# A change to a kernel

A Trainium2 kernel in raw Bass. Each change is traced through the code before it is run; then its result is given, and at the end why.

## The inputs

From the reference program:

~~~python
kernel_name = 'mk_xattn_ffn_d1_seqx_r8_75fbd6'
~~~

The reference program's inputs, by name, type and shape:

~~~text
x: float32 [2, 512, 128]
ctx_1024: float32 [2, 154, 128]
L0_xattn_ln_m_g: float32 [128]
L0_xattn_ln_m_b: float32 [128]
L0_xattn_ln_l_g: float32 [128]
L0_xattn_ln_l_b: float32 [128]
L0_xattn_Wq: float32 [128, 1024]
L0_xattn_Wkv: float32 [128, 2048]
L0_xattn_Wout: float32 [1024, 128]
L0_ffn_Wg: float32 [128, 8]
L0_ffn_W1: float32 [8, 128, 256]
L0_ffn_b1: float32 [8, 256]
L0_ffn_W2: float32 [8, 256, 128]
L0_ffn_b2: float32 [8, 128]
~~~

## The kernel

This version passes the check below. Parts that the changes do not touch are left out, as marked.

~~~python
from contextlib import ExitStack
import concourse.bass as bass
from concourse import mybir
F32 = mybir.dt.float32
F32R = mybir.dt.float32r
ALU = mybir.AluOpType
ACT = mybir.ActivationFunctionType
AX = mybir.AxisListType
P = 128
B, N, D = 2, 512, 128
M = 154
H, HD = 16, 64
PAIRS = H // 2
STEPS = PAIRS * B
J = N + M
JP = J + 2
JH = J // 2
QT = N // P
KT = 6
KP = J // KT
TILES = 2 * QT
CT = 2
CP = M // CT
E, HID, TOPK = 8, 256, 2
HC = HID // P
EPS = 1e-5
SCALE = HD ** -0.5
TURN_A = {n: 2 * n - 3 for n in range(2, TILES)}
PVS = {n: n - 4 for n in range(4, TILES)}
PVS_LATE = {0: KT - 2, 1: KT - 1}
UNITS = {0: "Q", 2: "K0", 4: "K1", 6: "V0", 7: "V1"}
TURN_B = {n: 2 * n - 2 for n in range(1, TILES - 1)}
O_COPY = 2
SPLIT_V = 7
SPLIT_QK = 6
RING = 6
def unit_of(beat, last):
    kind = UNITS.get(beat)
    return None if last and kind and kind[0] in "QK" else kind
def xattn_moe(nc, x, ctx_in, g_m, b_m, g_l, b_l, wq, wkv, wout, wg, w1, b1, w2, b2, out):
    with ExitStack() as stack:
        def sb(name, shape, dt=F32):
            return stack.enter_context(nc.sbuf_tensor(name, shape, dt))
        def ps(name, shape):
            return stack.enter_context(nc.psum_tensor(name, shape, F32))
        def sem(name):
            return stack.enter_context(nc.semaphore(name))
        x_tok = sb("x_tok", [P, B, QT, D])
        ctx_tok = sb("ctx_tok", [CP, B, CT, D])
        rows = sb("rows", [E * HC + 4, P])
        cols = sb("cols", [P, E * HC + 4])
        ident = sb("ident", [P, P])
# ... lines 53 to 55 left out
        moments = sb("moments", [P, B, QT + CT, 2])
        var_eps = sb("var_eps", [P, B, QT + CT])
        rstd = sb("rstd", [P, B, QT + CT])
        normed = sb("normed", [P, B, QT + CT, D])
        kv_t = sb("kv_t", [P, B, JP])
        kv_hi = sb("kv_hi", [P, B, JP], F32R)
        kv_lo = sb("kv_lo", [P, B, JP], F32R)
        wqk_raw = sb("wqk_raw", [P, 2, P])
        wqk_hi = sb("wqk_hi", [P, 2, P], F32R)
        wqk_lo = sb("wqk_lo", [P, 2, P], F32R)
        wv_raw = sb("wv_raw", [P, P])
        wv_hi = sb("wv_hi", [P, P], F32R)
        wv_lo = sb("wv_lo", [P, P], F32R)
        q_st = sb("q_st", [P, B, 2, 2, N], F32R)
        k_pair = sb("k_pair", [P, 2, JP], F32R)
        k_st = sb("k_st", [P, B, 2, JP], F32R)
# ... lines 72 to 78 left out
        wout_sb = sb("wout_sb", [P, PAIRS, D])
        w1_sb = sb("w1_sb", [P, E, HID])
        w1_hi = sb("w1_hi", [P, E, HID], F32R)
        w1_lo = sb("w1_lo", [P, E, HID], F32R)
        w2_sb = sb("w2_sb", [P, E * HC, D])
        wg_sb = sb("wg_sb", [P, E])
        b2_sb = sb("b2_sb", [E, D])
# ... lines 86 to 100 left out
        slots = ps("slots", [P, 2, 2, N])
        turned = ps("turned", [P, 2, N])
        proj = ps("proj", [P, N])
        o_ps = ps("o_ps", [P, N])
        hid_ps = slots[:, :, :, :].rearrange("p a b n -> p (a b) n")
        x_in = [sem(f"x_in{b}") for b in range(B)]
        ctx_loaded = sem("ctx_loaded")
        rows_loaded = sem("rows_loaded")
        wqk_loaded = sem("wqk_loaded")
        wv_loaded = sem("wv_loaded")
        w1_loaded = sem("w1_loaded")
        tail_loaded = sem("tail_loaded")
        consts = sem("consts")
        cols_turned = sem("cols_turned")
        cols_ready = sem("cols_ready")
        setup_p = sem("setup_p")
        setup_v = sem("setup_v")
        var_ready = sem("var_ready")
        rstd_ready = sem("rstd_ready")
        normed_ready = sem("normed_ready")
        norm_turned = sem("norm_turned")
        kv_ready = sem("kv_ready")
        kv_hi_ready = sem("kv_hi_ready")
        kv_lo_ready = sem("kv_lo_ready")
        wqk_hi_ready = sem("wqk_hi_ready")
        wqk_split = sem("wqk_split")
        wv_hi_ready = sem("wv_hi_ready")
        wv_split = sem("wv_split")
# ... lines 129 to 135 left out
        prob_done = sem("prob_done")
        q_hi_done = sem("q_hi_done")
        q_lo_done = sem("q_lo_done")
        q_doubled = sem("q_doubled")
        k_hi_done = sem("k_hi_done")
        k_lo_done = sem("k_lo_done")
        k_stacked = sem("k_stacked")
        v_copied = sem("v_copied")
        turn_ready = sem("turn_ready")
        even_copied = sem("even_copied")
# ... lines 146 to 171 left out
        wq_pair = wq.rearrange("d (r c) -> d r c", c=P)
        wkv_pair = wkv.rearrange("d (r c) -> d r c", c=P)
        def in_step(run):
            def for_engine(eng):
                for b in range(B):
                    run(0, b, b, b, False)
                with eng.Fori(1, PAIRS - 1) as pair:
                    for b in range(B):
                        run(pair, b, 2 * pair + b, B, False)
                for b in range(B):
                    run(PAIRS - 1, b, 2 * (PAIRS - 1) + b, B, b == B - 1)
            return for_engine
        @block.sync
        def _(sp):
            for b in range(B):
                sp.dma_start(x_tok[:, b], x[b].rearrange("(t p) d -> p t d", p=P)).then_inc(x_in[b], 16)
                if b == 0:
                    sp.dma_start(ctx_tok[:, :, :, :].rearrange("p b t d -> p (b t) d"),
                                 ctx_in.rearrange("b (t p) d -> p (b t) d", p=CP)).then_inc(ctx_loaded, 16)
            sp.dma_start(wv_raw[:, :], wkv_pair[:, PAIRS]).then_inc(wv_loaded, 16)
            def load_qk(pair):
                sp.wait_ge(wqk_split, pair)
                sp.dma_start(wqk_raw[:, 0], wq_pair[:, bass.ds(pair, 1)]).then_inc(wqk_loaded, 16)
                sp.dma_start(wqk_raw[:, 1], wkv_pair[:, bass.ds(pair, 1)]).then_inc(wqk_loaded, 16)
            def load_v(pair):
                sp.wait_ge(wv_split, pair)
                sp.dma_start(wv_raw[:, :], wkv_pair[:, bass.ds(pair + PAIRS, 1)]).then_inc(wv_loaded, 16)
            def spread(b, step):
                sp.wait_ge(q_lo_done, 2 * (step + 1))
                for h in range(2):
                    own, other = slice(h * HD, (h + 1) * HD), slice((1 - h) * HD, (2 - h) * HD)
                    sp.dma_start(q_st[other, b, h].bitcast(F32), q_st[own, b, h].bitcast(F32)) \
                      .then_inc(q_doubled, 16)
                sp.wait_ge(k_lo_done, 2 * (step + 1))
                for h in range(2):
                    for part in range(2):
                        sp.dma_start(k_st[part * HD:(part + 1) * HD, b, h, :].bitcast(F32),
                                     k_pair[h * HD:(h + 1) * HD, part, :].bitcast(F32)).then_inc(k_stacked, 16)
            spread(0, 0)
            load_qk(1)
            spread(1, 1)
            load_v(1)
            with sp.Fori(1, PAIRS - 1) as pair:
                spread(0, 2 * pair)
                load_qk(pair + 1)
                spread(1, 2 * pair + 1)
                load_v(pair + 1)
            spread(0, STEPS - 2)
            spread(1, STEPS - 1)
            for b in range(B):
                sp.wait_ge(acc_v, QT * E * (b + 1))
                sp.dma_start(out[b].rearrange("(t p) d -> p t d", p=P), acc[:, b]).then_inc(stored, 16)
            sp.wait_ge(stored, 16 * B)
        @block.tensor
        def _(pe):
            def three(out_ap, st_hi, st_lo, mv_hi, mv_lo):
                pe.matmul(out_ap, st_hi, mv_hi, start=True, stop=False)
                pe.matmul(out_ap, st_hi, mv_lo, start=False, stop=False)
                return pe.matmul(out_ap, st_lo, mv_hi, start=False, stop=True)
            def scores(b, step, n, first):
                h, t, slot = n // QT, n % QT, n % 2
                if n < 2:
                    if first:
                        pe.wait_ge(exp_done, TILES * (step - 1) + n + 7)
                else:
                    pe.wait_ge(exp_done, TILES * step + n - 1)
                if n == 0:
                    pe.wait_ge(q_doubled, 32 * (step + 1))
                    pe.wait_ge(k_stacked, 64 * (step + 1))
                for part in range(2):
                    for half in range(2):
                        mm = pe.matmul(slots[:, slot, half, 0:JH + 1], q_st[:, b, h, part, t * P:(t + 1) * P],
                                       k_st[:, b, h, half * JH:half * JH + JH + 1],
                                       start=(part == 0), stop=(part == 1))
                mm.then_inc(scores_ready, 1)
            def project_q(b):
                three(proj[:, :], wqk_hi[:, 0, :], wqk_lo[:, 0, :], kv_hi[:, b, 0:N], kv_lo[:, b, 0:N]) \
                    .then_inc(q_ready, 1)
            def project_k(b, half):
                at = slice(half * JP // 2, (half + 1) * JP // 2)
                three(proj[:, 0:JP // 2], wqk_hi[:, 1, :], wqk_lo[:, 1, :], kv_hi[:, b, at], kv_lo[:, b, at]) \
                    .then_inc(k_ready, 1)
            def project_v(b, half):
                for k in range(KT // 2):
                    kt = half * KT // 2 + k
                    at = slice(kt * KP, (kt + 1) * KP)
                    mm = three(proj[0:KP, k * P:(k + 1) * P], kv_hi[:, b, at], kv_lo[:, b, at],
                               wv_hi[:, :], wv_lo[:, :])
                mm.then_inc(v_ready, 1)
            def project(pair, b, step, first, last, kind):
                if kind == "Q":
                    if first == 0 and b == 0:
                        pe.wait_ge(k_lo_done, 2)
                        pe.wait_ge(kv_lo_ready, 2)
                    else:
                        pe.wait_ge(v_copied, 2 * step)
                    pe.wait_ge(wqk_split, pair + b + 1)
                    project_q(1 - b)
                elif kind == "K0":
                    pe.wait_ge(q_lo_done, 2 * (step + 2))
                    project_k(1 - b, 0)
                elif kind == "K1":
                    pe.wait_ge(k_lo_done, 2 * (step + 2) - 1)
                    project_k(1 - b, 1)
                elif kind == "V0":
                    if last:
                        pe.wait_ge(v_copied, 2 * step)
                    else:
                        pe.wait_ge(k_lo_done, 2 * (step + 2))
                    pe.wait_ge(wv_split, pair + 1)
                    project_v(b, 0)
                else:
                    pe.wait_ge(v_copied, 2 * step + 1)
                    project_v(b, 1)
            def turn(b, of, i, no_earlier=False):
                kt, h = i // 2, i % 2
                if i < 2:
                    pe.wait_ge(prob_done, TILES * of + QT * (h + 1))
                g = i - 2
                if g >= 0 or not no_earlier:
                    pe.wait_ge(even_copied if g % 2 == 0 else odd_copied, 6 * of + g // 2 + 1)
                for t in range(QT):
                    mm = pe.transpose(turned[0:KP, i % 2, t * P:(t + 1) * P],
                                      probs[:, b, h * QT + t, kt * KP:(kt + 1) * KP], ident[:, :])
                mm.then_inc(turn_ready, 1)
            def pv(b, of, kt, no_earlier=False):
                if kt == 0:
                    pe.wait_ge(v_copied, 2 * (of + 1))
# ... lines 300 to 303 left out
                for h in range(2):
                    mm = pe.matmul(o_ps[h * HD:(h + 1) * HD, :], v_sb[0:KP, b, kt, h * HD:(h + 1) * HD],
                                   ring[0:KP, (2 * kt + h) % RING, :], start=(kt == 0), stop=(kt == KT - 1))
                mm.then_inc(pv_done, 1)
            pe.wait_ge(consts, 1)
            pe.wait_ge(rows_loaded, 16 * 5)
            pe.transpose(o_ps[:, 0:E * HC + 4], rows[:, :], ident[0:E * HC + 4, 0:E * HC + 4]) \
              .then_inc(cols_turned, 1)
            for b in range(B):
                pe.wait_ge(normed_ready, (QT + CT) * (b + 1))
                if b == 1:
                    pe.wait_ge(kv_ready, 3)
                for t in range(QT):
                    pe.transpose(turned[:, 0, t * P:(t + 1) * P], normed[:, b, t, :], ident[:, :])
                for t in range(CT):
                    mm = pe.transpose(turned[:, 1, t * CP:(t + 1) * CP], normed[0:CP, b, QT + t, :],
                                      ident[0:CP, 0:CP])
                mm.then_inc(norm_turned, 1)
                if b == 0:
                    pe.wait_ge(kv_lo_ready, 1)
                    pe.wait_ge(wqk_split, 1)
                    project_q(0)
                    pe.wait_ge(q_lo_done, 2)
                    project_k(0, 0)
                    pe.wait_ge(k_lo_done, 1)
                    project_k(0, 1)
            pe.wait_ge(kv_ready, 5)
            def run(pair, b, step, first, last):
                for n in range(TILES):
                    scores(b, step, n, first)
                    if first >= 1 and n in TURN_A:
                        turn(1 - b, step - 1, TURN_A[n], no_earlier=(first == 1))
                    if n in PVS_LATE and first >= 2:
                        pv(b, step - 2, PVS_LATE[n])
                    if first >= 1 and n in PVS:
                        pv(1 - b, step - 1, PVS[n], no_earlier=(first == 1))
                    if unit_of(n, last):
                        project(pair, b, step, first, last, unit_of(n, last))
                    if first >= 1 and n in TURN_B:
                        turn(1 - b, step - 1, TURN_B[n], no_earlier=(first == 1))
            in_step(run)(pe)
            def out_project(b, bank):
                for t in range(QT):
                    for r in range(PAIRS):
                        mm = pe.matmul(bank[:, t * P:(t + 1) * P], o_t[:, b, r, t * P:(t + 1) * P],
                                       wout_sb[:, r, :], start=(r == 0), stop=(r == PAIRS - 1))
                mm.then_inc(out_proj, 1)
            def turn_x2(b):
                pe.wait_ge(normed_ready, B * (QT + CT) + QT * (b + 1))
                if b:
                    pe.wait_ge(acc_ready, 1)
                for t in range(QT):
                    mm = pe.transpose(proj[:, t * P:(t + 1) * P], normed[:, b, t, :], ident[:, :])
                mm.then_inc(x2_turned, 1)
            def logits(b):
                pe.wait_ge(x2_copied, b + 1)
                pe.wait_ge(o_copied, STEPS) if b == 0 else pe.wait_ge(score_copied, 1)
                for t in range(QT):
                    mm = pe.matmul(o_ps[:, t * E:(t + 1) * E], kv_t[:, b, t * P:(t + 1) * P], wg_sb[:, :],
                                   start=True, stop=True)
                mm.then_inc(logits_ready, 1)
            def bias_term(b):
                pe.wait_ge(score_ready, b + 1)
                for t in range(QT):
                    mm = pe.transpose(o_ps[0:E, t * P:(t + 1) * P], score[:, b, t, :], ident[:, :])
                mm.then_inc(score_turned, 1)
                pe.wait_ge(score_copied, b + 1)
                pe.wait_ge(x2_lo, b + 1)
                for t in range(QT):
                    mm = pe.matmul(proj[:, t * P:(t + 1) * P], score_t[:, b, t * P:(t + 1) * P],
                                   b2_sb[:, :], start=True, stop=True)
                mm.then_inc(bias_ready, 1)
            def hidden(g):
                b, e = g // E, g % E
# ... lines 378 to 388 left out
            def expert_out(g):
                e = g % E
                if g >= 2:
                    pe.wait_ge(acc_v, QT * (g - 1))
                elif g == 0:
                    pe.wait_ge(odd_copied, 6 * STEPS)
                pe.wait_ge(relu_done, HC * (g + 1))
                for t in range(QT):
                    for c in range(HC):
                        mm = pe.matmul(turned[:, g % 2, t * P:(t + 1) * P],
                                       ring[:, (g * HC + c) % RING, t * P:(t + 1) * P],
                                       w2_sb[:, e * HC + c, :], start=(c == 0), stop=(c == HC - 1))
                mm.then_inc(y_ready, 1)
# ... lines 402 to 426 left out
            expert_out(B * E - 1)
        @block.scalar
        def _(act):
            act.dma_start(rows[0:E * HC, :], b1.rearrange("e (c p) -> (e c) p", p=P)).then_inc(rows_loaded, 16)
            for n, v in enumerate([g_l, b_l, g_m, b_m]):
                act.dma_start(rows[E * HC + n:E * HC + n + 1, :], v.rearrange("(a d) -> a d", a=1)) \
                   .then_inc(rows_loaded, 16)
            act.dma_start(wqk_raw[:, 0], wq_pair[:, 0]).then_inc(wqk_loaded, 16)
            act.dma_start(wqk_raw[:, 1], wkv_pair[:, 0]).then_inc(wqk_loaded, 16)
            act.dma_start(w1_sb[:, :, :], w1.rearrange("e d h -> d e h")).then_inc(w1_loaded, 16)
            act.dma_start(wout_sb[:, :, :], wout.rearrange("(r p) d -> p r d", p=P)).then_inc(tail_loaded, 16)
            act.dma_start(w2_sb[:, :, :], w2.rearrange("e (c p) d -> p (e c) d", p=P)).then_inc(tail_loaded, 16)
            act.dma_start(wg_sb[:, :], wg).then_inc(tail_loaded, 16)
            act.dma_start(b2_sb[:, :], b2).then_inc(tail_loaded, 16)
            def split_qk(n):
                act.wait_ge(wqk_loaded, 32 * (n + 1))
                act.copy(wqk_hi[:, :, :], wqk_raw[:, :, :]).then_inc(wqk_hi_ready, 1)
            def split_v(n):
                act.wait_ge(wv_loaded, 16 * (n + 1))
                act.copy(wv_hi[:, :], wv_raw[:, :]).then_inc(wv_hi_ready, 1)
            def q_high(b, step):
                act.wait_ge(q_ready, step + 1)
                for h in range(2):
                    own = slice(h * HD, (h + 1) * HD)
                    act.activation(q_st[own, b, h, 0, :], proj[own, :], ACT.Copy, scale=SCALE) \
                       .then_inc(q_hi_done, 1)
            def k_high(step, half, none_before=False):
                act.wait_ge(k_ready, 2 * step + half + 1)
                if half == 0 and not none_before:
                    act.wait_ge(k_stacked, 64 * step)
                at = slice(half * JP // 2, (half + 1) * JP // 2)
                act.copy(k_pair[:, 0, at], proj[:, 0:JP // 2]).then_inc(k_hi_done, 1)
            def copy_v(b, step, half):
                act.wait_ge(v_ready, 2 * step + half + 1)
                kts = slice(half * KT // 2, (half + 1) * KT // 2)
                act.copy(v_sb[0:KP, b, kts].rearrange("p k c -> p (k c)"), proj[0:KP, 0:KT // 2 * P]) \
                   .then_inc(v_copied, 1)
            def copy_turned(of, i, no_earlier):
                act.wait_ge(turn_ready, 2 * KT * of + i + 1)
                if not (no_earlier and i < RING):
                    act.wait_ge(pv_done, KT * of + (i - RING) // 2 + 1)
                act.copy(ring[0:KP, i % RING, :], turned[0:KP, i % 2, :]).then_inc(even_copied, 1)
            act.wait_ge(cols_turned, 1)
            act.copy(cols[:, :], o_ps[:, 0:E * HC + 4]).then_inc(cols_ready, 1)
            split_qk(0)
            split_v(0)
            act.wait_ge(kv_ready, 3)
            act.copy(kv_hi[:, 0, :], kv_t[:, 0, :]).then_inc(kv_hi_ready, 1)
            q_high(0, 0)
            k_high(0, 0, none_before=True)
            k_high(0, 1)
            act.wait_ge(kv_ready, 5)
            act.copy(kv_hi[:, 1, :], kv_t[:, 1, :]).then_inc(kv_hi_ready, 1)
            def run(pair, b, step, first, last):
                for n in range(TILES):
                    kind = unit_of(n, last)
                    act.wait_ge(max_done, TILES * step + n + 1)
                    act.activation(probs[:, b, n, :].rearrange("p (a n) -> p a n", a=2),
                                   slots[:, n % 2, :, 0:JH], ACT.Exp, bias=neg_max[:, b, n:n + 1],
                                   accum_out=sums[:, b, n:n + 1]).then_inc(exp_done, 1)
                    if kind == "Q":
                        q_high(1 - b, step + 1)
                    elif kind and kind[0] == "K":
                        k_high(step + 1, int(kind[1]))
                    elif kind:
                        copy_v(b, step, int(kind[1]))
                    if first >= 1 and n in TURN_B:
                        copy_turned(step - 1, TURN_B[n], first == 1)
                    if b == 1 and n == SPLIT_V and not last:
                        act.wait_ge(v_ready, 2 * (step + 1))
                        split_v(pair + 1)
                    if b == 0 and n == SPLIT_QK and not (first == B and isinstance(pair, int)):
                        act.wait_ge(k_ready, 2 * (step + 2))
                        split_qk(pair + 1)
# ... lines 501 to 503 left out
            def gate_exp_of(b):
                act.wait_ge(gate_sub, b + 1)
                act.activation(g_exp[:, b], g_sub[:, b], ACT.Exp).then_inc(gate_exp, 1)
            def copy_x2(b):
                act.wait_ge(x2_turned, b + 1)
                act.copy(kv_t[:, b, 0:N], proj[:, :]).then_inc(x2_copied, 1)
                act.copy(kv_hi[:, b, 0:N], proj[:, :]).then_inc(x2_hi, 1)
            def relu(n):
                act.wait_ge(hid_ready, n + 1)
                if n >= RING:
                    act.wait_ge(y_ready, (n - RING) // HC + 1)
                act.activation(ring[:, n % RING, :], hid_ps[:, n % 4, :], ACT.Relu,
                               bias=cols[:, n % (E * HC):n % (E * HC) + 1]).then_inc(relu_done, 1)
            def copy_scores(b):
                act.wait_ge(score_turned, b + 1)
                act.copy(score_t[:, b, :], o_ps[0:E, :]).then_inc(score_copied, 1)
# ... lines 520 to 532 left out
        def _(dve):
            own = [0]
            def chained(op):
                op.then_inc(setup_v, 1)
                own[0] += 1
                dve.wait_ge(setup_v, own[0])
            def moments_of(b, tiles):
                for n, tile in tiles:
                    ins = dve.bn_stats(stats[0:tile.shape[0], b, n, :], tile)
                chained(ins)
                for n, tile in tiles:
                    ins = dve.bn_aggr(moments[0:tile.shape[0], b, n, :], stats[0:tile.shape[0], b, n, :])
                chained(ins)
            def apply_norm(b, tiles):
                for n, tile in tiles:
                    r = tile.shape[0]
                    dve.tensor_scalar(normed[0:r, b, n, :], tile, moments[0:r, b, n, 0:1],
                                      rstd[0:r, b, n:n + 1], ALU.subtract, ALU.mult).then_inc(normed_ready, 1)
            def q_low(b, step):
                for h in range(2):
                    own = slice(h * HD, (h + 1) * HD)
                    dve.wait_ge(q_hi_done, 2 * step + h + 1)
                    dve.scalar_tensor_tensor(q_st[own, b, h, 1, :], proj[own, :], SCALE,
                                             q_st[own, b, h, 0, :].bitcast(F32), ALU.mult, ALU.subtract) \
                       .then_inc(q_lo_done, 1)
            def k_low(step, half, none_before=False):
                dve.wait_ge(k_hi_done, 2 * step + half + 1)
                if half == 0 and not none_before:
                    dve.wait_ge(k_stacked, 64 * step)
                at = slice(half * JP // 2, (half + 1) * JP // 2)
                dve.tensor_tensor(k_pair[:, 1, at], proj[:, 0:JP // 2], k_pair[:, 0, at].bitcast(F32),
                                  ALU.subtract).then_inc(k_lo_done, 1)
            chained(dve.memset(moments[:, :, :, :], 1.0))
            dve.memset(kv_t[:, :, J:JP], 0.0).then_inc(kv_ready, 1)
            for b in range(B):
                if b == 0:
                    pass
                dve.wait_ge(x_in[b], 16)
                dve.wait_ge(ctx_loaded, 16)
                tiles = [(t, x_tok[:, b, t, :]) for t in range(QT)] + \
                        [(QT + t, ctx_tok[:, b, t, :]) for t in range(CT)]
                moments_of(b, tiles)
                dve.tensor_scalar(var_eps[:, b, 0:QT], moments[:, b, 0:QT, 1], 1.0 + EPS, EPS * EPS,
                                  ALU.mult, ALU.add).then_inc(var_ready, 1)
                dve.tensor_scalar(var_eps[:, b, QT:QT + CT], moments[:, b, QT:QT + CT, 1], EPS, None,
                                  ALU.add).then_inc(var_ready, 1)
                if b == 0:
                    dve.wait_ge(wqk_hi_ready, 1)
                    dve.tensor_tensor(wqk_lo[:, :, :], wqk_raw[:, :, :], wqk_hi[:, :, :].bitcast(F32),
                                      ALU.subtract).then_inc(wqk_split, 1)
                    dve.wait_ge(wv_hi_ready, 1)
                    dve.tensor_tensor(wv_lo[:, :], wv_raw[:, :], wv_hi[:, :].bitcast(F32),
                                      ALU.subtract).then_inc(wv_split, 1)
                dve.wait_ge(rstd_ready, b + 1)
                apply_norm(b, tiles)
                dve.wait_ge(norm_turned, b + 1)
                if b == 0:
                    dve.wait_ge(cols_ready, 1)
                g = E * HC
                dve.tensor_scalar(kv_t[:, b, 0:N], turned[:, 0, :], cols[:, g:g + 1], cols[:, g + 1:g + 2],
                                  ALU.mult, ALU.add).then_inc(kv_ready, 1)
                dve.tensor_scalar(kv_t[:, b, N:J], turned[:, 1, 0:M], cols[:, g + 2:g + 3],
                                  cols[:, g + 3:g + 4], ALU.mult, ALU.add).then_inc(kv_ready, 1)
                dve.wait_ge(kv_hi_ready, b + 1)
                dve.tensor_tensor(kv_lo[:, b, :], kv_t[:, b, :], kv_hi[:, b, :].bitcast(F32), ALU.subtract) \
                   .then_inc(kv_lo_ready, 1)
                if b == 0:
                    q_low(0, 0)
                    k_low(0, 0, none_before=True)
                    k_low(0, 1)
            def copy_turned(of, i, no_earlier):
                dve.wait_ge(turn_ready, 2 * KT * of + i + 1)
                if not (no_earlier and i < RING):
                    dve.wait_ge(pv_done, KT * of + (i - RING) // 2 + 1)
                dve.tensor_copy(ring[0:KP, i % RING, :], turned[0:KP, i % 2, :]).then_inc(odd_copied, 1)
            def reciprocal(b, step, n):
                dve.wait_ge(exp_done, TILES * step + n + 1)
                dve.reciprocal(recips[:, b, n:n + 1], sums[:, b, n:n + 1]).then_inc(recip_done, 1)
            def copy_output(b, of, pair):
                dve.wait_ge(pv_done, KT * (of + 1))
                if isinstance(pair, int):
                    to = o_t[:, b, pair, :]
                else:
                    to = o_t[:, b, bass.ds(pair, 1), :].rearrange("p a n -> p (a n)")
                dve.tensor_copy(to, o_ps[:, :]).then_inc(o_copied, 1)
            def run(pair, b, step, first, last):
                for n in range(TILES):
                    kind = unit_of(n, last)
                    dve.wait_ge(scores_ready, TILES * step + n + 1)
                    dve.tensor_reduce(neg_max[:, b, n:n + 1], slots[:, n % 2, :, 0:JH], AX.XY, ALU.max,
                                      negate=True).then_inc(max_done, 1)
                    if first >= 1 and n in TURN_A:
                        copy_turned(step - 1, TURN_A[n], first == 1)
                    if n >= 1:
                        reciprocal(b, step, n - 1)
                    elif first >= 1:
                        reciprocal(1 - b, step - 1, TILES - 1)
                    before = unit_of(n - 1, last)
                    if before == "Q":
                        q_low(1 - b, step + 1)
                    elif before and before[0] == "K":
                        k_low(step + 1, int(before[1]))
                    if n == O_COPY and first >= 2:
                        copy_output(b, step - 2, pair - 1)
                    if b == 1 and n == SPLIT_V and not last:
                        dve.wait_ge(wv_hi_ready, pair + 2)
                        dve.tensor_tensor(wv_lo[:, :], wv_raw[:, :], wv_hi[:, :].bitcast(F32),
                                          ALU.subtract).then_inc(wv_split, 1)
                    if b == 0 and n == SPLIT_QK and not (first == B and isinstance(pair, int)):
                        dve.wait_ge(wqk_hi_ready, pair + 2)
                        dve.tensor_tensor(wqk_lo[:, :, :], wqk_raw[:, :, :], wqk_hi[:, :, :].bitcast(F32),
                                          ALU.subtract).then_inc(wqk_split, 1)
            in_step(run)(dve)
            reciprocal(1, STEPS - 1, TILES - 1)
            copy_output(0, STEPS - 2, PAIRS - 1)
            def x1_and_moments(b, bank):
                dve.wait_ge(out_proj, b + 1)
                dve.tensor_tensor(acc[:, b].rearrange("p t d -> p (t d)"), bank,
                                  x_tok[:, b].rearrange("p t d -> p (t d)"), ALU.add).then_inc(x1_ready, 1)
                dve.wait_ge(x1_ready, b + 1)
                moments_of(b, [(t, acc[:, b, t, :]) for t in range(QT)])
                dve.tensor_scalar(var_eps[:, b, 0:QT], moments[:, b, 0:QT, 1], EPS, None, ALU.add) \
                   .then_inc(var_ready, 1)
            def norm_x1(b):
                dve.wait_ge(rstd_ready, B + b + 1)
                apply_norm(b, [(t, acc[:, b, t, :]) for t in range(QT)])
            def split_x2(b):
                dve.wait_ge(x2_hi, b + 1)
                dve.tensor_tensor(kv_lo[:, b, 0:N], proj[:, :], kv_hi[:, b, 0:N].bitcast(F32),
                                  ALU.subtract).then_inc(x2_lo, 1)
            def gate_start(b):
                dve.wait_ge(logits_ready, b + 1)
                lg = o_ps[:, 0:QT * E].rearrange("p (t e) -> p t e", e=E)
                chained(dve.tensor_reduce(g_neg[:, b, :], lg, AX.X, ALU.max))
                dve.tensor_tensor(g_sub[:, b], lg, g_neg[:, b, :].unsqueeze(2).to_broadcast([P, QT, E]),
                                  ALU.subtract).then_inc(gate_sub, 1)
# ... lines 669 to 691 left out
            def add_bias(b):
                dve.wait_ge(bias_ready, b + 1)
                dve.tensor_tensor(acc[:, b].rearrange("p t d -> p (t d)"), proj[:, :],
                                  acc[:, b].rearrange("p t d -> p (t d)"), ALU.add).then_inc(acc_ready, 1)
                dve.wait_ge(acc_ready, b + 1)
# ... lines 697 to 727 left out
        def _(pool):
            ones = pool.memset(ident[:, :], 0.0)
            ones.then_inc(setup_p, 1)
            pool.memset(earlier[:, :, :], 1.0).then_inc(setup_p, 1)
            pool.memset(half_power[:, :], -0.5).then_inc(setup_p, 1)
            pool.wait_ge(setup_p, 3)
            pool.affine_select(out=ident[:, :], in_=ident[:, :], compare_op=ALU.not_equal, fill=1.0,
                               base=0, pattern=[[-1, P]], channel_multiplier=1).then_inc(consts, 1)
            pool.affine_select(out=earlier[:, :, :], in_=earlier[:, :, :], compare_op=ALU.is_ge, fill=0.0,
                               base=-1, pattern=[[1, E], [-1, E]], channel_multiplier=0).then_inc(consts, 1)
            for b in range(B):
                pool.wait_ge(var_ready, 2 * (b + 1))
                pool.tensor_tensor(rstd[:, b, :], var_eps[:, b, :], half_power[:, :], ALU.pow) \
                    .then_inc(rstd_ready, 1)
            def run(pair, b, step, first, last):
                for n in range(TILES):
                    pool.wait_ge(recip_done, TILES * step + n + 1)
                    pool.tensor_tensor(probs[:, b, n, :], probs[:, b, n, :],
                                       recips[:, b, n:n + 1].to_broadcast([P, J]), ALU.mult) \
                        .then_inc(prob_done, 1)
            in_step(run)(pool)
            def split_w1(e):
                pool.tensor_copy(w1_hi[:, e, :], w1_sb[:, e, :]).then_inc(w1_hi_ready, 1)
                pool.wait_ge(w1_hi_ready, e + 1)
                pool.tensor_tensor(w1_lo[:, e, :], w1_sb[:, e, :], w1_hi[:, e, :].bitcast(F32), ALU.subtract) \
                    .then_inc(w1_split, 1)
            def scale_of(b):
                pool.wait_ge(var_ready, 2 * B + b + 1)
                pool.tensor_tensor(rstd[:, b, 0:QT], var_eps[:, b, 0:QT], half_power[:, 0:QT], ALU.pow) \
                    .then_inc(rstd_ready, 1)
            pool.wait_ge(w1_loaded, 16)
            for e in range(5):
                split_w1(e)
            scale_of(0)
            for e in range(5, E):
                split_w1(e)
            scale_of(1)
_INS = ['x', 'ctx_1024', 'L0_xattn_ln_m_g', 'L0_xattn_ln_m_b', 'L0_xattn_ln_l_g', 'L0_xattn_ln_l_b',
        'L0_xattn_Wq', 'L0_xattn_Wkv', 'L0_xattn_Wout', 'L0_ffn_Wg', 'L0_ffn_W1', 'L0_ffn_b1',
        'L0_ffn_W2', 'L0_ffn_b2']
def kernel(**inputs):
# ... lines 769 to 774 left out
    for name in _INS:
        a = _np.ascontiguousarray(inputs[name])
        arrays[f"in_{name}"] = a
        args.append(nc.dram_tensor(f"in_{name}", a.shape, _mybir.dt.from_np(a.dtype), kind="ExternalInput").ap())
    out = nc.dram_tensor("out_0", (B, N, D), _mybir.dt.float32, kind="ExternalOutput").ap()
# ... lines 780 to 783 left out
~~~

## The check

Each version is built for the chip and then run in the instruction-level simulator with its race detector on. The run must end, and the outputs must be finite and agree with the reference within bounds. A version can fail by a data race, a semaphore race, a deadlock, NaN or inf, wrong values, a read of memory that it has not written, or a refusal by the build. The simulator fills memory that was never written with NaN and refuses most reads of bytes that still belong to an earlier tile.

## Change 1, to the kernel above

~~~diff
--- before.py
+++ after.py
@@ -102,6 +102,7 @@
         turned = ps("turned", [P, 2, N])
         proj = ps("proj", [P, N])
         o_ps = ps("o_ps", [P, N])
+        first_k = [slots[:, 0, half, :] for half in range(2)]
         hid_ps = slots[:, :, :, :].rearrange("p a b n -> p (a b) n")
         x_in = [sem(f"x_in{b}") for b in range(B)]
         ctx_loaded = sem("ctx_loaded")
@@ -118,6 +119,7 @@
         var_ready = sem("var_ready")
         rstd_ready = sem("rstd_ready")
         normed_ready = sem("normed_ready")
+        normed1_ready = sem("normed1_ready")
         norm_turned = sem("norm_turned")
         kv_ready = sem("kv_ready")
         kv_hi_ready = sem("kv_hi_ready")
@@ -188,6 +190,7 @@
                 if b == 0:
                     sp.dma_start(ctx_tok[:, :, :, :].rearrange("p b t d -> p (b t) d"),
                                  ctx_in.rearrange("b (t p) d -> p (b t) d", p=CP)).then_inc(ctx_loaded, 16)
+            sp.dma_start(rows[0:E * HC, :], b1.rearrange("e (c p) -> (e c) p", p=P)).then_inc(rows_loaded, 16)
             sp.dma_start(wv_raw[:, :], wkv_pair[:, PAIRS]).then_inc(wv_loaded, 16)
             def load_qk(pair):
                 sp.wait_ge(wqk_split, pair)
@@ -196,19 +199,29 @@
             def load_v(pair):
                 sp.wait_ge(wv_split, pair)
                 sp.dma_start(wv_raw[:, :], wkv_pair[:, bass.ds(pair + PAIRS, 1)]).then_inc(wv_loaded, 16)
-            def spread(b, step):
+            def spread_q(b, step):
                 sp.wait_ge(q_lo_done, 2 * (step + 1))
                 for h in range(2):
                     own, other = slice(h * HD, (h + 1) * HD), slice((1 - h) * HD, (2 - h) * HD)
                     sp.dma_start(q_st[other, b, h].bitcast(F32), q_st[own, b, h].bitcast(F32)) \
                       .then_inc(q_doubled, 16)
+            def spread_k(b, step):
                 sp.wait_ge(k_lo_done, 2 * (step + 1))
                 for h in range(2):
                     for part in range(2):
                         sp.dma_start(k_st[part * HD:(part + 1) * HD, b, h, :].bitcast(F32),
                                      k_pair[h * HD:(h + 1) * HD, part, :].bitcast(F32)).then_inc(k_stacked, 16)
-            spread(0, 0)
+            def spread(b, step):
+                spread_q(b, step)
+                spread_k(b, step)
+            spread_k(0, 0)
+            spread_q(0, 0)
             load_qk(1)
+            sp.dma_start(w1_sb[:, :, :], w1.rearrange("e d h -> d e h")).then_inc(w1_loaded, 16)
+            sp.dma_start(wout_sb[:, :, :], wout.rearrange("(r p) d -> p r d", p=P)).then_inc(tail_loaded, 16)
+            sp.dma_start(w2_sb[:, :, :], w2.rearrange("e (c p) d -> p (e c) d", p=P)).then_inc(tail_loaded, 16)
+            sp.dma_start(wg_sb[:, :], wg).then_inc(tail_loaded, 16)
+            sp.dma_start(b2_sb[:, :], b2).then_inc(tail_loaded, 16)
             spread(1, 1)
             load_v(1)
             with sp.Fori(1, PAIRS - 1) as pair:
@@ -235,6 +248,8 @@
                         pe.wait_ge(exp_done, TILES * (step - 1) + n + 7)
                 else:
                     pe.wait_ge(exp_done, TILES * step + n - 1)
+                if n == 1 and not first:
+                    pe.wait_ge(kv_lo_ready, 2 * B)
                 if n == 0:
                     pe.wait_ge(q_doubled, 32 * (step + 1))
                     pe.wait_ge(k_stacked, 64 * (step + 1))
@@ -247,9 +262,9 @@
             def project_q(b):
                 three(proj[:, :], wqk_hi[:, 0, :], wqk_lo[:, 0, :], kv_hi[:, b, 0:N], kv_lo[:, b, 0:N]) \
                     .then_inc(q_ready, 1)
-            def project_k(b, half):
+            def project_k(b, half, bank=proj):
                 at = slice(half * JP // 2, (half + 1) * JP // 2)
-                three(proj[:, 0:JP // 2], wqk_hi[:, 1, :], wqk_lo[:, 1, :], kv_hi[:, b, at], kv_lo[:, b, at]) \
+                three(bank[:, 0:JP // 2], wqk_hi[:, 1, :], wqk_lo[:, 1, :], kv_hi[:, b, at], kv_lo[:, b, at]) \
                     .then_inc(k_ready, 1)
             def project_v(b, half):
                 for k in range(KT // 2):
@@ -261,8 +276,7 @@
             def project(pair, b, step, first, last, kind):
                 if kind == "Q":
                     if first == 0 and b == 0:
-                        pe.wait_ge(k_lo_done, 2)
-                        pe.wait_ge(kv_lo_ready, 2)
+                        pe.wait_ge(q_lo_done, 2)
                     else:
                         pe.wait_ge(v_copied, 2 * step)
                     pe.wait_ge(wqk_split, pair + b + 1)
@@ -309,25 +323,23 @@
             pe.wait_ge(rows_loaded, 16 * 5)
             pe.transpose(o_ps[:, 0:E * HC + 4], rows[:, :], ident[0:E * HC + 4, 0:E * HC + 4]) \
               .then_inc(cols_turned, 1)
-            for b in range(B):
-                pe.wait_ge(normed_ready, (QT + CT) * (b + 1))
-                if b == 1:
-                    pe.wait_ge(kv_ready, 3)
-                for t in range(QT):
-                    pe.transpose(turned[:, 0, t * P:(t + 1) * P], normed[:, b, t, :], ident[:, :])
+            def turn_inputs(b, bank):
+                for t in range(QT):
+                    pe.transpose(bank[:, 0, t * P:(t + 1) * P], normed[:, b, t, :], ident[:, :])
                 for t in range(CT):
-                    mm = pe.transpose(turned[:, 1, t * CP:(t + 1) * CP], normed[0:CP, b, QT + t, :],
+                    mm = pe.transpose(bank[:, 1, t * CP:(t + 1) * CP], normed[0:CP, b, QT + t, :],
                                       ident[0:CP, 0:CP])
                 mm.then_inc(norm_turned, 1)
-                if b == 0:
-                    pe.wait_ge(kv_lo_ready, 1)
-                    pe.wait_ge(wqk_split, 1)
-                    project_q(0)
-                    pe.wait_ge(q_lo_done, 2)
-                    project_k(0, 0)
-                    pe.wait_ge(k_lo_done, 1)
-                    project_k(0, 1)
-            pe.wait_ge(kv_ready, 5)
+            pe.wait_ge(normed_ready, QT + CT)
+            turn_inputs(0, turned)
+            pe.wait_ge(kv_lo_ready, 1)
+            pe.wait_ge(wqk_split, 1)
+            project_k(0, 0, first_k[0])
+            project_q(0)
+            pe.wait_ge(kv_lo_ready, 2)
+            project_k(0, 1, first_k[1])
+            pe.wait_ge(normed1_ready, QT + CT)
+            turn_inputs(1, slots[:, 1])
             def run(pair, b, step, first, last):
                 for n in range(TILES):
                     scores(b, step, n, first)
@@ -349,7 +361,7 @@
                                        wout_sb[:, r, :], start=(r == 0), stop=(r == PAIRS - 1))
                 mm.then_inc(out_proj, 1)
             def turn_x2(b):
-                pe.wait_ge(normed_ready, B * (QT + CT) + QT * (b + 1))
+                pe.wait_ge(normed_ready, QT + CT + QT * (b + 1))
                 if b:
                     pe.wait_ge(acc_ready, 1)
                 for t in range(QT):
@@ -427,17 +439,11 @@
             expert_out(B * E - 1)
         @block.scalar
         def _(act):
-            act.dma_start(rows[0:E * HC, :], b1.rearrange("e (c p) -> (e c) p", p=P)).then_inc(rows_loaded, 16)
+            act.dma_start(wqk_raw[:, 1], wkv_pair[:, 0]).then_inc(wqk_loaded, 16)
+            act.dma_start(wqk_raw[:, 0], wq_pair[:, 0]).then_inc(wqk_loaded, 16)
             for n, v in enumerate([g_l, b_l, g_m, b_m]):
                 act.dma_start(rows[E * HC + n:E * HC + n + 1, :], v.rearrange("(a d) -> a d", a=1)) \
                    .then_inc(rows_loaded, 16)
-            act.dma_start(wqk_raw[:, 0], wq_pair[:, 0]).then_inc(wqk_loaded, 16)
-            act.dma_start(wqk_raw[:, 1], wkv_pair[:, 0]).then_inc(wqk_loaded, 16)
-            act.dma_start(w1_sb[:, :, :], w1.rearrange("e d h -> d e h")).then_inc(w1_loaded, 16)
-            act.dma_start(wout_sb[:, :, :], wout.rearrange("(r p) d -> p r d", p=P)).then_inc(tail_loaded, 16)
-            act.dma_start(w2_sb[:, :, :], w2.rearrange("e (c p) d -> p (e c) d", p=P)).then_inc(tail_loaded, 16)
-            act.dma_start(wg_sb[:, :], wg).then_inc(tail_loaded, 16)
-            act.dma_start(b2_sb[:, :], b2).then_inc(tail_loaded, 16)
             def split_qk(n):
                 act.wait_ge(wqk_loaded, 32 * (n + 1))
                 act.copy(wqk_hi[:, :, :], wqk_raw[:, :, :]).then_inc(wqk_hi_ready, 1)
@@ -450,12 +456,12 @@
                     own = slice(h * HD, (h + 1) * HD)
                     act.activation(q_st[own, b, h, 0, :], proj[own, :], ACT.Copy, scale=SCALE) \
                        .then_inc(q_hi_done, 1)
-            def k_high(step, half, none_before=False):
+            def k_high(step, half, none_before=False, bank=proj):
                 act.wait_ge(k_ready, 2 * step + half + 1)
                 if half == 0 and not none_before:
                     act.wait_ge(k_stacked, 64 * step)
                 at = slice(half * JP // 2, (half + 1) * JP // 2)
-                act.copy(k_pair[:, 0, at], proj[:, 0:JP // 2]).then_inc(k_hi_done, 1)
+                act.copy(k_pair[:, 0, at], bank[:, 0:JP // 2]).then_inc(k_hi_done, 1)
             def copy_v(b, step, half):
                 act.wait_ge(v_ready, 2 * step + half + 1)
                 kts = slice(half * KT // 2, (half + 1) * KT // 2)
@@ -470,13 +476,15 @@
             act.copy(cols[:, :], o_ps[:, 0:E * HC + 4]).then_inc(cols_ready, 1)
             split_qk(0)
             split_v(0)
-            act.wait_ge(kv_ready, 3)
-            act.copy(kv_hi[:, 0, :], kv_t[:, 0, :]).then_inc(kv_hi_ready, 1)
+            def inputs_high(b):
+                for i, at in enumerate([slice(0, N), slice(N, JP)]):
+                    act.wait_ge(kv_ready, 2 * b + i + 2)
+                    act.copy(kv_hi[:, b, at], kv_t[:, b, at]).then_inc(kv_hi_ready, 1)
+            inputs_high(0)
+            k_high(0, 0, none_before=True, bank=first_k[0])
             q_high(0, 0)
-            k_high(0, 0, none_before=True)
-            k_high(0, 1)
-            act.wait_ge(kv_ready, 5)
-            act.copy(kv_hi[:, 1, :], kv_t[:, 1, :]).then_inc(kv_hi_ready, 1)
+            k_high(0, 1, bank=first_k[1])
+            inputs_high(1)
             def run(pair, b, step, first, last):
                 for n in range(TILES):
                     kind = unit_of(n, last)
@@ -555,51 +563,51 @@
                     dve.scalar_tensor_tensor(q_st[own, b, h, 1, :], proj[own, :], SCALE,
                                              q_st[own, b, h, 0, :].bitcast(F32), ALU.mult, ALU.subtract) \
                        .then_inc(q_lo_done, 1)
-            def k_low(step, half, none_before=False):
+            def k_low(step, half, none_before=False, bank=proj):
                 dve.wait_ge(k_hi_done, 2 * step + half + 1)
                 if half == 0 and not none_before:
                     dve.wait_ge(k_stacked, 64 * step)
                 at = slice(half * JP // 2, (half + 1) * JP // 2)
-                dve.tensor_tensor(k_pair[:, 1, at], proj[:, 0:JP // 2], k_pair[:, 0, at].bitcast(F32),
+                dve.tensor_tensor(k_pair[:, 1, at], bank[:, 0:JP // 2], k_pair[:, 0, at].bitcast(F32),
                                   ALU.subtract).then_inc(k_lo_done, 1)
             chained(dve.memset(moments[:, :, :, :], 1.0))
             dve.memset(kv_t[:, :, J:JP], 0.0).then_inc(kv_ready, 1)
+            def input_tiles(b):
+                return [(t, x_tok[:, b, t, :]) for t in range(QT)] + \
+                       [(QT + t, ctx_tok[:, b, t, :]) for t in range(CT)]
             for b in range(B):
-                if b == 0:
-                    pass
                 dve.wait_ge(x_in[b], 16)
                 dve.wait_ge(ctx_loaded, 16)
-                tiles = [(t, x_tok[:, b, t, :]) for t in range(QT)] + \
-                        [(QT + t, ctx_tok[:, b, t, :]) for t in range(CT)]
-                moments_of(b, tiles)
+                moments_of(b, input_tiles(b))
                 dve.tensor_scalar(var_eps[:, b, 0:QT], moments[:, b, 0:QT, 1], 1.0 + EPS, EPS * EPS,
                                   ALU.mult, ALU.add).then_inc(var_ready, 1)
                 dve.tensor_scalar(var_eps[:, b, QT:QT + CT], moments[:, b, QT:QT + CT, 1], EPS, None,
                                   ALU.add).then_inc(var_ready, 1)
-                if b == 0:
-                    dve.wait_ge(wqk_hi_ready, 1)
-                    dve.tensor_tensor(wqk_lo[:, :, :], wqk_raw[:, :, :], wqk_hi[:, :, :].bitcast(F32),
-                                      ALU.subtract).then_inc(wqk_split, 1)
-                    dve.wait_ge(wv_hi_ready, 1)
-                    dve.tensor_tensor(wv_lo[:, :], wv_raw[:, :], wv_hi[:, :].bitcast(F32),
-                                      ALU.subtract).then_inc(wv_split, 1)
-                dve.wait_ge(rstd_ready, b + 1)
-                apply_norm(b, tiles)
+            dve.wait_ge(rstd_ready, 1)
+            apply_norm(0, input_tiles(0))
+            dve.wait_ge(wqk_hi_ready, 1)
+            dve.tensor_tensor(wqk_lo[:, :, :], wqk_raw[:, :, :], wqk_hi[:, :, :].bitcast(F32),
+                              ALU.subtract).then_inc(wqk_split, 1)
+            dve.wait_ge(wv_hi_ready, 1)
+            dve.tensor_tensor(wv_lo[:, :], wv_raw[:, :], wv_hi[:, :].bitcast(F32),
+                              ALU.subtract).then_inc(wv_split, 1)
+            def inputs_low(b, bank):
                 dve.wait_ge(norm_turned, b + 1)
-                if b == 0:
-                    dve.wait_ge(cols_ready, 1)
                 g = E * HC
-                dve.tensor_scalar(kv_t[:, b, 0:N], turned[:, 0, :], cols[:, g:g + 1], cols[:, g + 1:g + 2],
+                dve.tensor_scalar(kv_t[:, b, 0:N], bank[:, 0, :], cols[:, g:g + 1], cols[:, g + 1:g + 2],
                                   ALU.mult, ALU.add).then_inc(kv_ready, 1)
-                dve.tensor_scalar(kv_t[:, b, N:J], turned[:, 1, 0:M], cols[:, g + 2:g + 3],
+                dve.tensor_scalar(kv_t[:, b, N:J], bank[:, 1, 0:M], cols[:, g + 2:g + 3],
                                   cols[:, g + 3:g + 4], ALU.mult, ALU.add).then_inc(kv_ready, 1)
-                dve.wait_ge(kv_hi_ready, b + 1)
-                dve.tensor_tensor(kv_lo[:, b, :], kv_t[:, b, :], kv_hi[:, b, :].bitcast(F32), ALU.subtract) \
-                   .then_inc(kv_lo_ready, 1)
-                if b == 0:
-                    q_low(0, 0)
-                    k_low(0, 0, none_before=True)
-                    k_low(0, 1)
+                for i, at in enumerate([slice(0, N), slice(N, JP)]):
+                    dve.wait_ge(kv_hi_ready, 2 * b + i + 1)
+                    dve.tensor_tensor(kv_lo[:, b, at], kv_t[:, b, at], kv_hi[:, b, at].bitcast(F32),
+                                      ALU.subtract).then_inc(kv_lo_ready, 1)
+            dve.wait_ge(cols_ready, 1)
+            inputs_low(0, turned)
+            k_low(0, 0, none_before=True, bank=first_k[0])
+            q_low(0, 0)
+            k_low(0, 1, bank=first_k[1])
+            inputs_low(1, slots[:, 1])
             def copy_turned(of, i, no_earlier):
                 dve.wait_ge(turn_ready, 2 * KT * of + i + 1)
                 if not (no_earlier and i < RING):
@@ -739,6 +747,12 @@
                 pool.wait_ge(var_ready, 2 * (b + 1))
                 pool.tensor_tensor(rstd[:, b, :], var_eps[:, b, :], half_power[:, :], ALU.pow) \
                     .then_inc(rstd_ready, 1)
+            pool.wait_ge(rstd_ready, B)
+            for n in range(QT + CT):
+                tile = x_tok[:, 1, n, :] if n < QT else ctx_tok[:, 1, n - QT, :]
+                r = tile.shape[0]
+                pool.tensor_scalar(normed[0:r, 1, n, :], tile, moments[0:r, 1, n, 0:1],
+                                   rstd[0:r, 1, n:n + 1], ALU.subtract, ALU.mult).then_inc(normed1_ready, 1)
             def run(pair, b, step, first, last):
                 for n in range(TILES):
                     pool.wait_ge(recip_done, TILES * step + n + 1)
~~~

### Trace

**1. Hunks in order.**
- `first_k` names `slots[:, 0, half, :]`; `normed1_ready` is new.
- SP: gains the `b1` load into `rows`; `spread` is split into `spread_q`/`spread_k`, with K first at step 0; the w1, wout, w2, wg and b2 loads move here from Activation.
- PE `scores`: `kv_lo_ready >= 2*B` at `n == 1 and not first`. `project_k` takes a bank.
- PE `project` "Q", first case: `k_lo_done >= 2` and `kv_lo_ready >= 2` go; `q_lo_done >= 2` comes.
- PE prologue: K half 0, Q, K half 1, then `turn_inputs(1, slots[:, 1])`; `kv_ready` waits of 3 and 5 go. `turn_x2` count changes.
- Activation: wqk loads first; `k_high` takes a bank; `kv_hi` is made in two column pieces per batch.
- DVE: both moments first, norm of batch 0 only, weight splits, then `inputs_low` in two pieces; `k_low` takes a bank.
- Pool: `normed[:, 1]` from six `tensor_scalar` instructions.

**2. Load counts.** `rows_loaded` gets 16 from SP and 64 from Activation; PE waits for `16 * 5` = 80, the full total, so mixed issuing engines do no harm. `wqk_loaded` reaches 32 before `split_qk(0)`, and `load_qk(1)` waits `wqk_split >= 1`, which follows both reads of `wqk_raw`. The w1 and tail loads keep their semaphores and totals.

**3. Banks of the prologue.** Each `[P, N]` fp32 piece is 2 KiB, one bank: slots take 0 to 3, turned 4 and 5, proj 6, o_ps 7. JP = 668, so a K half is 334 columns and fits. K half 0 goes to bank 0, K half 1 to bank 1, Q to proj, batch-1 transposes to banks 2 and 3. Activation reads bank 0 after `k_ready >= 1` and DVE after `k_hi_done >= 1`. For Q, both readers use proj together only on different 64-partition halves; the Trainium skill's PSUM page says different quadrants of one bank do not collide.

**4. Does the first score tile overwrite bank 0 or 1 too early?** `scores(0, 0, 0, 0)` waits `k_stacked >= 64`. The four K DMAs follow `k_lo_done >= 2`, which follows DVE's reads of both banks, themselves behind Activation's reads. These banks are safe.

**5. Banks 2 and 3.** `scores` at n = 1 writes `slots[:, 1]`, which DVE reads in `inputs_low(1, slots[:, 1])`. For b = 0 `first` is 0, so PE waits `kv_lo_ready >= 4`. That is the last increment of `inputs_low(1)`, after both bank reads, so the write at n = 1 is ordered.

**6. Column pieces.** `kv_ready`: memset 1, batch 0 gives 2 and 3, batch 1 gives 4 and 5; `inputs_high` waits for 2, 3, then 4, 5. `kv_hi_ready` waits are 1, 2, 3, 4. `kv_lo_ready` becomes 1 for batch 0 columns 0:512, 2 for 512:668, 3 for batch 1 columns 0:512, 4 for the rest. `project_k(0, 0)` reads 0:334 after 1; `project_q(0)` reads 0:512 after 1; `project_k(0, 1)` reads 334:668 after 2. Each batch-0 read has its count.

**7. Pool's norm.** Pool has passed `var_ready >= 4`, so `moments[:, 1]` is finished, and `rstd_ready >= 2` covers its own power results. The operands are all in SBUF. PE waits `normed1_ready >= 6`. DVE's `normed_ready` now totals 6 before the tail, then 10 and 14, matching `QT + CT + QT * (b + 1)`.

**8. Who orders the first read of batch 1's K/V inputs?** At step 0, n = 0, PE runs `scores(b, step, n, first)` and then `project(...)` in the same beat, since `UNITS` has `0: "Q"`. The waits there are `q_lo_done >= 2` and `wqk_split >= 0 + 0 + 1`. Then `project_q(1 - b)` is `project_q(1)`, reading `kv_hi[:, 1, 0:N]` and `kv_lo[:, 1, 0:N]`.
The writers are `inputs_high(1)` on Activation and `inputs_low(1, ...)` on DVE; the low piece is complete at `kv_lo_ready` 3.

**9. Could an earlier PE wait imply count 3?** Values PE holds by then:
- `kv_lo_ready >= 2`: batch 0 only.
- `normed1_ready >= 6`: Pool only.
- `q_doubled >= 32`, `k_stacked >= 64`: imply `q_lo_done` 2 and `k_lo_done` 2. DVE issues `k_low(0, 1, ...)` before `inputs_low(1, ...)`, so these say nothing of the latter.
- `q_lo_done >= 2`, `wqk_split >= 1`: earlier still on DVE.

The wait of 4 sits in `scores` at n = 1, which PE reaches only after `project_q(1)` has been issued. The old code had `kv_lo_ready >= 2` in this branch, when 2 meant batch 1 was done, and `kv_ready >= 5`; both are gone. So nothing orders the PE reads behind the two writes.

**10. How close in time?** `inputs_low(1)` itself starts behind `norm_turned >= 2`, which comes from PE's `turn_inputs(1, ...)`. After that PE needs only the possibly finished spread DMAs and one group of score matmuls, while DVE needs two `tensor_scalar` passes, an Activation copy and a subtract. PE may well read before the write, giving unwritten bytes, but the missing order exists on every schedule.

**11. Rest.** Deadlock: DVE waits for `norm_turned` 2, PE gives it before `run`, and PE's wait of 4 needs only Activation and DVE prologue work; no cycle. Proj reuse by `project_q(1)` is closed by `q_lo_done >= 2`, as K no longer uses proj. Lines of `hidden` are left out and are not judged.

**12. Weighing.** The only fault found is the unordered read of `kv_hi[:, 1, 0:N]` and `kv_lo[:, 1, 0:N]` by `project_q(1)` at step 0, n = 0. The forecast is a data race reported on SBUF; a report of unwritten memory or NaN is the less likely face of the same fault.

Verdict before the run: it fails with a data race (chance of passing: 4 in 100).

### Result

The version failed with a data race.

~~~text
RaceCondition: Single-core race (core 0)
READ(kv_hi) without proper synchronization with prior op WRITE(kv_hi) which is Activation instruction #16, but this READ is only synchronized with Activation instructions through #15.
Prior Instruction I-1712 : ACT TensorCopy wait:S[kv_ready]>=4 out=[dt.float32r@kv_hi_set+668:[[1336, 128], [1, 512]]] in=[dt.float32@kv_t_set+668:[[1336, 128], [1, 512]]]  update:S[kv_hi_ready]++1
Current Instruction I-193 :  PE Matmult wait:S[wqk_split]>=1 out=[dt.float32@proj_set:[[512, 128], [1, 512]]] in=[dt.float32r@kv_hi_set+668:[[1336, 128], [1, 512]], dt.float32r@wqk_hi_set:[[256, 128], [1, 128]]] start_tensor_calc=True stop_tensor_calc=False tile_size=(128, 128) tile_position=(0, 0) 
~~~

## Trying a fix

Steps 8 and 9 found it: PE I-193, waiting `wqk_split` >= 1, is `project_q(1)`; I-1712, Activation #16, writes `kv_hi[:, 1, 0:N]`, while PE knows only #15. The "Q" branch must wait for `kv_lo_ready` 3; later batch-1 reads already follow the wait for 4.

~~~diff
--- before.py
+++ after.py
@@ -278,4 +278,5 @@
                     if first == 0 and b == 0:
                         pe.wait_ge(q_lo_done, 2)
+                        pe.wait_ge(kv_lo_ready, 3)
                     else:
                         pe.wait_ge(v_copied, 2 * step)
~~~

Count 3 comes after DVE's low piece, which waited for `kv_hi_ready` 3, so both writes of columns 0:512 precede `project_q(1)`. The fourth increment follows on the same engine. PE has already issued `turn_inputs(1, ...)`, so no cycle forms. The remaining risk is a second fault hidden by the first, perhaps in left-out lines; the printed bank, count and Pool orderings check out. Chance of passing: 88 in 100.

The patched version passed the check.

The run confirms that count 3 orders `project_q(1)` behind both writes, and no second fault shows; the patched version was not run on a chip. The patch cures the fault and adds no more order than that read needs: the last piece, count 4, is still awaited only at n = 1. No part of the change is given up. The other hunks passed together with it, and none was tested alone.

## Why change 1 failed

The deciding rule is on the Trainium skill's architecture page: engines run in parallel and only semaphores order them, so a read of what another engine wrote needs a wait, its own or one its engine passed earlier, that covers that write. Before the change, `pe.wait_ge(kv_lo_ready, 2)` in the "Q" branch gave that, because 2 then meant that all of batch 1 was done. A chip could multiply stale or half-written bytes; how often was not tested.

The trace in hindsight. The forecast was right, and by the real cause. Steps 8 and 9 decided it: they list the waits that PE holds before `project_q(1)`, those up to `turn_inputs(0, turned)` apart, conclude that nothing orders its reads behind the two writes, and place the wait for 4 after the read. The recounted values hold: 80 for `rows_loaded`, 1 to 4 for `kv_lo_ready`, 10 and 14 for `normed_ready`.

The result settles step 12's doubt about the form of the report: a race, with no complaint of unwritten memory first. The unordered read of `kv_lo` is not named by the message but follows from the same lines, and the one wait added in the patched version covers both operands. Step 11 set aside `hidden`, and the pass of the patched version shows no fault there.

To carry over. When a wait is moved or recounted because a producer now increments per piece, list every consumer the old wait covered, including reads issued between the old and the new place, and check that a wait at or before each one still orders it behind the writes of its own batch and piece.
